# A change to a kernel

A Trainium2 kernel in raw Bass. Each change is traced through the code before it is run; then its result is given, and at the end why.

## The inputs

From the reference program:

~~~python
kernel_name = 'mk_xattn_ffn_d2_seqx_r4_d69b72'
~~~

The reference program's inputs, by name, type and shape:

~~~text
x: float32 [2, 512, 1024]
ctx_4096: float32 [2, 1024, 1024]
mask_SxS2_bk0: bool [512, 1024]
L0_xattn_w_q: float32 [1024, 1024]
L0_xattn_w_k: float32 [256, 1024]
L0_xattn_w_v: float32 [256, 1024]
L0_xattn_w_out: float32 [1024, 1024]
L0_ffn_W_base: float32 [1024, 1024]
L0_ffn_b_base: float32 [1024]
L0_ffn_enc0: float32 [32, 1024]
L0_ffn_enc1: float32 [8, 1024]
L0_ffn_coefs0: float32 [3, 1024, 32]
L0_ffn_coefs1: float32 [3, 1024, 8]
L0_ffn_mask0: bool [3, 1024, 32]
L0_ffn_mask1: bool [3, 1024, 8]
L1_xattn_x1_scale: float32 [1]
L1_xattn_x1_zp: float32 [1]
L1_xattn_x2_scale: float32 [1]
L1_xattn_x2_zp: float32 [1]
L1_ffn_W_res: float32 [16, 1024]
L1_ffn_W_pre: float32 [4, 1024]
L1_ffn_W_post: float32 [4, 1024]
L1_ffn_H_res_base: float32 [4, 4]
L1_ffn_H_pre_base: float32 [4]
L1_ffn_H_post_base: float32 [4]
L1_ffn_gate: float32 [1]
L1_ffn_W_branch: float32 [256, 256]
~~~

## The kernel

This version passes the check below. Parts that the changes do not touch are left out, as marked.

~~~python
from contextlib import ExitStack
import numpy as np
import concourse.bass as bass
import concourse.mybir as mybir
F32 = mybir.dt.float32
F32R = mybir.dt.float32r
BF16 = mybir.dt.bfloat16
U8 = mybir.dt.uint8
ALU = mybir.AluOpType
ACT = mybir.ActivationFunctionType
AX = mybir.AxisListType
ds = bass.ds
P = 128
B, S, D = 2, 512, 1024
S2 = 1024
TOK = B * S
# ... lines 17 to 20 left out
BG = B * GROUPS
KVT = GROUPS * DH // P
QT = S // P
NK = S2 // P
HALF = 512
MASKED = 3.3895313892515355e38
LN_EPS = 1e-5
QMIN, QMAX, QMID = 0.0, 255.0, 128.0
# ... lines 29 to 45 left out
class Handover:
    def __init__(self, nc, right, stack):
# ... lines 48 to 53 left out
        self.Vs = self.XTh[:, 6, 0:2 * NK * DH].bitcast(F32).rearrange("p (u k d) -> p u k d", u=2, k=NK)
# ... lines 55 to 60 left out
    def store_last(self, sp, KHd, KLd):
        rows, cols = slice((B * KVT - 1) * P, B * KVT * P), slice(HALF, S2)
        sp.dma_start(KHd[rows, cols], self.oh[:, 1, :].bitcast(F32)).then_inc(self.stored[1], 16)
        sp.dma_start(KLd[rows, cols], self.ol[:, 1, :].bitcast(F32)).then_inc(self.stored[1], 16)
# ... lines 65 to 74 left out
def stage_a(nc, ident, hand, x, ctx_in, ctxT, mask, w_q, w_k, w_v, quant, QHd, QLd, KHd, KLd, Vd, Q2d):
    with ExitStack() as stack:
        def sb(name, shape, dt=F32):
            return stack.enter_context(nc.sbuf_tensor(name, shape, dt))
        def sem(name):
            return stack.enter_context(nc.semaphore(name))
# ... lines 81 to 86 left out
        vst = [XS[:, r:r + 2, :].rearrange("p a n -> p (a n)").rearrange("p (g k d) -> p g k d", g=GROUPS, k=NK)
# ... lines 88 to 91 left out
        q2 = sb("a_q2", [P, 2, D], BF16)
# ... lines 93 to 100 left out
        psT = stack.enter_context(nc.psum_tensor("a_psT", [P, 2, KT, P], F32))
# ... lines 102 to 169 left out
        def _(sp):
# ... lines 171 to 174 left out
            def load_first_w(w, cols):
                src, r = weights(w)
                done = w_first[w] if cols is PART[0] else w_in[w]
                sp.dma_start(wst[:, w, cols], src[r * P:(r + 1) * P, cols]).then_inc(done, 16)
# ... lines 179 to 191 left out
            def store_q2(c):
                sp.wait_ge(q_step, c * 2 + 5)
                sp.dma_start(Q2d[c * P:(c + 1) * P, :], q2[:, c % 2, :]).then_inc(q2_stored[c % 2], 16)
            def store(m):
# ... lines 196 to 200 left out
                else:
                    b = int(m >= M_K1)
                    rows = slice(b * GROUPS * DH + r * P, b * GROUPS * DH + (r + 1) * P)
                    cols = slice(m % 2 * HALF, (m % 2 + 1) * HALF)
                    hi_dst, lo_dst = KHd[rows, cols], KLd[rows, cols]
# ... lines 206 to 268 left out
        def _(pe):
            def turn(src, s):
                for k in range(KT):
                    last = pe.transpose(psT[:, s % 2, k, :], src[:, k * P:(k + 1) * P], ident[:])
# ... lines 273 to 290 left out
            def product(m, mh, ml):
                w, cols = m // 2, slice(m % 2 * HALF, (m % 2 + 1) * HALF)
                pe.wait_ge(w_split, tile_parts(w))
                pe.wait_ge(mm_free, m + 1)
                for k in range(KT):
                    for a, b in ((WTh, mh), (WTh, ml), (WTl, mh)):
                        last = pe.matmul(psM[:, m % 4, :], a[:, w % 2, k, :], b[:, k, cols],
# ... lines 298 to 349 left out
        def _(act):
# ... lines 351 to 375 left out
            def tokens_hi(t):
                act.wait_ge(turned, t + 1)
                act.activation(XTh[:, :, t * P:(t + 1) * P], psT[:, t % 2, :, :], ACT.Copy).then_inc(x_hi, 1)
# ... lines 379 to 430 left out
        def _(dve):
# ... lines 432 to 449 left out
            def tokens_lo(t):
                dve.wait_ge(x_hi, t + 1)
                c = slice(t * P, (t + 1) * P)
                lo_part(XTl[:, :, c], XTh[:, :, c], psT[:, t % 2, :, :], x_split)
# ... lines 454 to 459 left out
            def norm_scales(t):
# ... lines 461 to 464 left out
                dve.scalar_tensor_tensor(out=nmr[:, c], in0=mv[:, t, 0:1], scalar=-1.0, in1=rstd[:, c],
                                         op0=ALU.mult, op1=ALU.mult).then_inc(scales_ready, 1)
            def store_lo(m):
                dve.wait_ge(mm_hi, store_index(m) + 1)
                dve.scalar_tensor_tensor(out=ol[:, m % 2, :], in0=psM[:, m % 4, :],
                                         scalar=inv_root if M_Q <= m < M_K1 else 1.0,
                                         in1=oh[:, m % 2, :].bitcast(F32), op0=ALU.mult,
# ... lines 472 to 479 left out
            def quantise(c):
# ... lines 481 to 486 left out
                dve.tensor_scalar(q2[:, u, :], qy[:, u, :], ROUND, -(ROUND + QMID), ALU.add, ALU.add
# ... lines 488 to 555 left out
        def _(pool):
            identity(pool, ident, setup)
            pool.memset(eps[:], LN_EPS).then_inc(setup, 1)
            for t in range(NT):
# ... lines 560 to 565 left out
                pool.tensor_scalar(xn[:, t % 2, :], XS[:, t, :], rstd[:, t:t + 1], nmr[:, t:t + 1],
                                   ALU.mult, ALU.add).then_inc(xn_ready, 1)
            pool.wait_ge(par_ready, 1)
            pool.wait_ge(v_stored, 16)
            for c in range(2 * NK):
                pool.wait_ge(q_in[c % 2], 16 * (c // 2 + 1))
                pool.wait_ge(q_step, c * 2 + 1)
                pool.tensor_scalar(qy[:, c % 2, :], cst[:, c % 2, :], qinv[:, 0:1], qs[:, 1:2], ALU.mult, ALU.add
                                   ).then_inc(q_scaled, 1)
class LastUnit:
    def __init__(self, stack, nc):
        def sem(name):
            return stack.enter_context(nc.semaphore(name))
# ... lines 579 to 585 left out
    def take(self, PT, Vs, rec, wide, sums, Os, AOs, psO, one):
        self.PT, self.Vs, self.rec, self.wide, self.sums, self.Os, self.AOs, self.psO, self.one = (
            PT, Vs, rec, wide, sums, Os, AOs, psO, one)
    def weigh(self, pe, kts):
        UQ = 2 * P
        pe.wait_ge(self.kept[kts[0] // (NK // 2)], BG * QT * HPG)
        for kt in kts:
            for h in range(HPG):
                last = pe.matmul(self.psO[h * DH:(h + 1) * DH, 1, UQ:2 * UQ], self.Vs[:, 1, kt, :],
                                 self.PT[:, 1, kt, h, :], start=(kt == 0), stop=(kt == NK - 1))
        if kts[-1] == NK - 1:
# ... lines 597 to 607 left out
    def reciprocals(self, dve):
        dve.reciprocal(self.rec[:, 1, :], self.sums[:, 1, :]).then_inc(self.rec_ready, 1)
    def spread_out(self, pool, u):
        n = QT * HPG
        pool.tensor_tensor(self.wide.rearrange("p t (h d) -> p (t h) d", d=DH),
                           self.rec[:, u, :].unsqueeze(2).to_broadcast([P, n, DH]),
                           self.one.unsqueeze(2).to_broadcast([P, n, DH]), ALU.mult).then_inc(self.rec_ready, 1)
# ... lines 615 to 617 left out
    def normalise(self, dve):
        dve.wait_ge(self.spread_done, BG)
        dve.wait_ge(self.stored[1], 16 * (BG // 2))
        dve.tensor_tensor(self.AOs[:, 1, :], self.psO[:, 1, :], self.Os[:], ALU.mult).then_inc(self.AO_ready, 1)
# ... lines 622 to 627 left out
def stage_b(nc, ident, hand, QHd, QLd, KHd, KLd, Vd, AOd, early, start_early_loads, end):
    with ExitStack() as stack:
        def sb(name, shape, dt=F32):
            return stack.enter_context(nc.sbuf_tensor(name, shape, dt))
        def sem(name):
            return stack.enter_context(nc.semaphore(name))
        STEPS = QT * HPG
        BODY = 2 * STEPS
        UNIT = 2 * HPG
        UQ = 2 * P
        assert UNIT == NK
        PR = 4
        PARTS = (slice(0, NK // 2), slice(NK // 2, NK))
        mins = sb("b_mins", [P, 4])
        sums = sb("b_sums", [P, 2, STEPS])
# ... lines 643 to 651 left out
        PT = sb("b_PT", [P, 2, NK, HPG, UQ])
        psS = stack.enter_context(nc.psum_tensor("b_psS", [P, 2, S2], F32))
        psT = stack.enter_context(nc.psum_tensor("b_psT", [P, NK, P], F32))
        psO = stack.enter_context(nc.psum_tensor("b_psO", [P, 2, S], F32))
        end.take(PT, Vs, rec, wide, sums, Os, AOs, psO, one)
# ... lines 657 to 671 left out
        def _(sp):
# ... lines 673 to 677 left out
            for u in range(2):
                sp.wait_ge(hand.stored[u], 32 * (KT + B * KVT))
                sp.wait_ge(hand.q2_stored[u], 16 * NK)
            sp.wait_ge(hand.v_stored, 16 * B)
# ... lines 682 to 694 left out
        def _(pe):
# ... lines 696 to 704 left out
            def weigh(it, k, first=False):
# ... lines 706 to 711 left out
                cols = slice(unit % 2 * UQ, (unit % 2 + 1) * UQ)
                for h in range(HPG):
                    last = pe.matmul(psO[h * DH:(h + 1) * DH, u, cols], Vs[:, u, kt, :], PT[:, unit % 2, kt, h, :],
                                     start=(kt == 0), stop=(kt == NK - 1))
                if kt == NK - 1:
# ... lines 717 to 723 left out
            def turn(it, k, first):
                pe.wait_ge(probs, it * BODY + (k + 1))
                for f in range(2):
                    if not (first and k == 0):
                        pe.wait_ge(kept[f], it * BODY + k)
                    for kt in range(NK)[PARTS[f]]:
                        last_t = pe.transpose(psT[:, kt, :], Pr[:, k % PR, kt * P:(kt + 1) * P], ident[:])
# ... lines 731 to 757 left out
        def _(act):
            def exponentials(it, k, first=False):
                if first and k == 1:
                    act.wait_ge(hand.v_stored, 16 * B)
# ... lines 762 to 769 left out
                act.activation(Pr[:, k % PR, :], Sc[:, k % 4, :], ACT.Exp, bias=mins[:, k % 4:k % 4 + 1], scale=-1.0,
                               accum_out=sums[:, u, j:j + 1]).then_inc(probs, 1)
            def keep(it, k, first=False):
# ... lines 773 to 776 left out
                act.copy(PT[:, (k // UNIT) % 2, PARTS[0], k % HPG, queries(k)], psT[:, PARTS[0], :]).then_inc(kept[0], 1)
# ... lines 778 to 799 left out
        def _(dve):
            def mask_min(it, k, first=False):
# ... lines 802 to 808 left out
                dve.tensor_tensor_reduce(out=Sc[:, k % 4, :], in0=psS[:, k % 2, :], in1=mbias[:, qt, :], scale=1.0,
                                         scalar=3.4e38, op0=ALU.add, op1=ALU.min,
                                         accum_out=mins[:, k % 4:k % 4 + 1]).then_inc(masked, 1)
            def keep(it, k, first=False):
# ... lines 813 to 816 left out
                dve.tensor_copy(PT[:, (k // UNIT) % 2, PARTS[1], k % HPG, queries(k)], psT[:, PARTS[1], :]
                                ).then_inc(kept[1], 1)
            def reciprocals(bg, u):
                dve.wait_ge(probs, (bg + 1) * STEPS)
                dve.reciprocal(rec[:, u, :], sums[:, u, :]).then_inc(rec_ready, 1)
            def normalise(bg, u, stores):
# ... lines 823 to 826 left out
                dve.tensor_tensor(AOs[:, u, :], psO[:, u, :], Os[:], ALU.mult).then_inc(AO_ready, 1)
# ... lines 828 to 842 left out
            dve.tensor_scalar(mbias[:, 0, HALF:], mk8[:, 0, HALF:], -MASKED, MASKED, ALU.mult, ALU.add
# ... lines 844 to 852 left out
        def _(pool):
            pool.wait_ge(hand.mask_in, 16)
            pool.tensor_scalar(mbias[:, 0, 0:HALF], mk8[:, 0, 0:HALF], -MASKED, MASKED, ALU.mult, ALU.add
                               ).then_inc(mbias_first, 1)
            for qt in range(1, QT):
                pool.tensor_scalar(mbias[:, qt, :], mk8[:, qt, :], -MASKED, MASKED, ALU.mult, ALU.add
                                   ).then_inc(gp_ready, 1)
            for u in range(2):
                pool.wait_ge(hand.stored[u], 32 * (KT + B * KVT))
# ... lines 862 to 890 left out
class QuantLoads:
    def __init__(self, nc, stack, right):
        self.WOh = right.enter_context(nc.sbuf_tensor("WOh", [P, KT, D], F32R, side="right"))
        self.q2 = self.WOh[:].bitcast(BF16).rearrange("p k (a n) -> p (k a) n", a=2)
        self.par = stack.enter_context(nc.sbuf_tensor("d_par", [P, 4], F32))
        self.par_in = stack.enter_context(nc.semaphore("d_par_in"))
        self.q2_in = [stack.enter_context(nc.semaphore(f"d_q2in{b}")) for b in range(B)]
    def start(self, sp, quant, Q2d):
        for i in range(4):
            sp.dma_start(self.par[:, i:i + 1], quant[i].partition_broadcast(P)).then_inc(self.par_in, 16)
        for b in range(B):
            rows = Q2d[b * S2:(b + 1) * S2, :].rearrange("(k p) n -> p k n", p=P)
            sp.dma_start(self.q2[:, b * NK:(b + 1) * NK, :], rows).then_inc(self.q2_in[b], 16)
class TailLoads:
    NL = STREAMS * STREAMS + 2 * STREAMS
    def __init__(self, nc, stack, at):
        def sb(name, shape, offset):
            return nc.alloc_sbuf_tensor_at(name, shape, F32, offset=at + offset)
        KB = 1024
        self.wn = sb("e_wn", [self.NL, D], 0)
        self.wb = sb("e_wb", [P, CH // P, CH], 4 * KB)
        self.base = sb("e_base", [P, self.NL], 6 * KB)
        self.gt = sb("e_gate", [P, 1], 6 * KB + 4 * self.NL)
        self.w_in = stack.enter_context(nc.semaphore("e_w_in"))
        self.par_in = stack.enter_context(nc.semaphore("e_par_in"))
    def start(self, sp, W_res, W_pre, W_post, H_res_base, H_pre_base, H_post_base, gate, W_branch):
        NR, NL, base = STREAMS * STREAMS, self.NL, self.base
        sp.dma_start(self.wn[0:NR, :], W_res).then_inc(self.w_in, 16)
        sp.dma_start(self.wn[NR:NR + STREAMS, :], W_pre).then_inc(self.w_in, 16)
        sp.dma_start(self.wn[NR + STREAMS:NL, :], W_post).then_inc(self.w_in, 16)
        sp.dma_start(self.wb[:], W_branch.rearrange("(k p) n -> p k n", p=P)).then_inc(self.par_in, 16)
        sp.dma_start(base[:, 0:NR], H_res_base.rearrange("i j -> (i j)").partition_broadcast(P)
                     ).then_inc(self.par_in, 16)
        sp.dma_start(base[:, NR:NR + STREAMS], H_pre_base.partition_broadcast(P)).then_inc(self.par_in, 16)
        sp.dma_start(base[:, NR + STREAMS:NL], H_post_base.partition_broadcast(P)).then_inc(self.par_in, 16)
        sp.dma_start(self.gt[:], gate.partition_broadcast(P)).then_inc(self.par_in, 16)
class Streams:
    def __init__(self, nc, stack):
        def sb(name, shape):
            return stack.enter_context(nc.sbuf_tensor(name, shape, F32))
        self.rstd, self.nmr, self.meansq = sb("rstd", [P, NT]), sb("nmr", [P, NT]), sb("meansq", [P, NT])
        self.rowterm = sb("rowterm", [P, NT])
        self.gate_exp = sb("gate_exp", [P, 1])
        self.LG = sb("logits", [P, NT, TailLoads.NL])
        self.XN = nc.alloc_sbuf_tensor_at("XN", [P, NT, D], F32, offset=nc.sbuf_base)
def stage_cd(nc, ident, XR, streams, right, early, late, tail_in, x, W_base, b_base, AOd, quant, Q2d, enc0, enc1, coefs0, coefs1, mask0,
            mask1, fourier, end, sems):
    with ExitStack() as stack:
        def sb(name, shape, dt=F32):
            return stack.enter_context(nc.sbuf_tensor(name, shape, dt))
        def sem(name):
            return stack.enter_context(nc.semaphore(name))
        def sb_right(name, shape):
            return stack.enter_context(nc.sbuf_tensor(name, shape, F32R, side="right"))
        rstd, nmr, meansq, rowterm, LG, XN = (streams.rstd, streams.nmr, streams.meansq, streams.rowterm, streams.LG,
                                              streams.XN)
        WOh, WOl = late.WOh, right.enter_context(nc.sbuf_tensor("WOl", [P, KT, D], F32R, side="right"))
        freed, KB = nc.sbuf_top, 1024
        colterm = nc.alloc_sbuf_tensor_at("d_colterm", [P, B, D], F32, offset=freed)
        y = nc.alloc_sbuf_tensor_at("d_y", [P, 2, D], F32, offset=freed + 8 * KB)
        q1 = nc.alloc_sbuf_tensor_at("d_q1", [P, 2, D], BF16, offset=freed + 16 * KB)
        q1T = nc.alloc_sbuf_tensor_at("d_q1T", [P, 2, KT, P], BF16, offset=freed + 20 * KB)
        tail = TailLoads(nc, sems, freed + 24 * KB)
        Lh, Ll = sb_right("c_Lh", [P, 2, KT, P]), sb_right("c_Ll", [P, 2, KT, P])
        WEh, WEl = sb("WEh", [P, KT, D], F32R), sb("WEl", [P, KT, D], F32R)
        top = nc.sbuf_base
        fr = nc.alloc_sbuf_tensor_at("c_fr", [P, KT, D], F32, offset=top - KT * D * 4)
# ... lines 958 to 964 stand in the diff
        st = sb("c_st", [P, 12])
        mv = sb("c_mv", [P, 2])
        sd = sb("c_sd", [P, 1])
        eps = sb("c_eps", [P, 1])
        NL = TailLoads.NL
        NR = STREAMS * STREAMS
        COLS = 4
        PAD = P // COLS
        LG_GROUPS = ((0, QT), (QT, NT - 2), (NT - 2, NT))
        xT = nc.alloc_sbuf_tensor_at("d_xT", [P, KT, S], F32, offset=top - 4 * D * 4)
        lt = nc.alloc_sbuf_tensor_at("d_lt", [P, TOK], F32, offset=top - 5 * D * 4)
        wT = sb("d_wT", [P, KT, PAD])
        q2, par, q2_in, par_in = late.q2, late.par, late.q2_in, late.par_in
        identb = sb("d_identb", [P, P], BF16)
        rowsum = sb("d_rowsum", [P, NT])
        inv1 = sb("d_inv1", [P, 1])
        s12 = sb("d_s12", [P, 1])
        dd = sb("d_dd", [P, 2])
        sd12 = sb("d_sd12", [P, 2])
        kdd = sb("d_kdd", [P, 1])
        qscale = sb("d_qscale", [P, NT])
        qbias = sb("d_qbias", [P, NT])
        moments = sb("d_moments", [P, NT, 2])
        sds = sb("d_sds", [P, NT])
# ... lines 989 to 994 stand in the diff
        c_shift = sb("d_c_shift", [P, NT])
        c_term = sb("d_c_term", [P, NT, NL])
        psM = stack.enter_context(nc.psum_tensor("c_psM", [P, 2, D], F32))
        psT = stack.enter_context(nc.psum_tensor("c_psT", [P, 1, KT, P], F32))
        psB32 = stack.enter_context(nc.psum_tensor("d_psB", [P, HALF], F32))
        psB = psB32[:].bitcast(BF16).rearrange("p (k n) -> p k n", k=KT)
        psL = stack.enter_context(nc.psum_tensor("d_psL", [P, HALF], F32))
        logits_ps = (psL[:], psL[:], psM[:, 1, 0:HALF])
        turned_ps = (psB32[:], psL[:], psM[:, 1, HALF:D])
        setup = sem("c_setup")
        low = sem("c_low")
        T_done = sem("c_Tdone")
        T_step = sem("c_Tstep")
        T_split = sem("c_Tsplit")
        stacks_in = sem("c_stacks")
        x_in = [sem("c_x_first"), sem("c_x_rest")]
        bias_in = sem("c_bias_in")
        low_in = sem("c_low_in")
        fr_in = sem("c_fr_in")
        wo_in, w_in, ao_in = early.wo_in, early.w_in, early.ao_in
        wo_hi = sem("c_wo_hi")
        wo_split = sem("c_wo_split")
        Et_ready = sem("c_Et")
        lowrank = sem("c_lowrank")
        w_added = sem("c_w_added")
        we_hi = sem("c_we_hi")
        we_split = sem("c_we_split")
        op_hi = sem("c_op_hi")
        op_split = sem("c_op_split")
        mm_done = sem("c_mm")
        added = sem("c_added")
        ln = sem("c_ln")
        std_ready = sem("c_std")
        norm_par = sem("c_normpar")
        waited = sem("c_waited")
        normed = sem("c_normed")
        xn_turned = sem("c_xnturned")
        biased = sem("c_biased")
        sum_operands = sem("d_sum_operands")
        quant_setup = sem("d_quant_setup")
        quant_par = sem("d_quant_par")
        summed = sem("d_summed")
        col_ready = sem("d_col")
        scaled = sem("d_scaled")
        clipped = sem("d_clipped")
        offset = sem("d_offset")
        q_turned = sem("d_turned")
        q_kept = sem("d_kept")
        corrected = sem("d_corrected")
        q_done = sem("d_mm")
        resid = sem("d_resid")
        q_stats = sem("d_stats")
        q_moments = sem("d_moments_ready")
        q_std = sem("d_std")
        q_inverse = sem("d_inverse")
# ... lines 1050 to 1078 left out
        def psX(t):
            return psM[:, 0, :].rearrange("p (k n) -> p k n", k=KT) if t == NT - 1 else psT[:, 0, :, :]
# ... lines 1081 to 1135 left out
        def _(pe):
            def turn(dst_slot, rows, done):
                for k in range(KT):
                    last = pe.transpose(psT[:, dst_slot, k, :], rows[:, k * P:(k + 1) * P], ident[:])
                last.then_inc(done, 1)
            def layer(n, u, w_hi, w_lo, count):
# ... lines 1142 to 1144 left out
                cols = slice(n * HALF, (n + 1) * HALF)
                for k in range(KT):
                    for i, (a, w) in enumerate(((Lh, w_hi), (Lh, w_lo), (Ll, w_hi))):
                        last = pe.matmul(psM[:, u, cols], a[:, u, k, :], w[:, k, cols],
# ... lines 1149 to 1151 left out
            def first_layer():
                for k in range(KT):
                    pe.wait_ge(wo_split, k + 2)
                    if k == FIRST:
                        pe.wait_ge(op_split, 1)
                    for i, (a, w) in enumerate(((Lh, WOh), (Lh, WOl), (Ll, WOh))):
                        for n in range(2):
                            cols = slice(n * HALF, (n + 1) * HALF)
                            last = pe.matmul(psM[:, 0, cols], a[:, 0, k, :], w[:, k, cols],
                                             start=(k == 0 and i == 0), stop=(k == KT - 1 and i == 2))
                    if k == SPREAD_AT:
                        end.spread(pe, ident)
                last.then_inc(mm_done, 1)
            def low_product():
                pe.wait_ge(fr_in, 16)
                pe.wait_ge(low, 5)
                for t in range(KT):
                    for n in range(2):
                        cols = slice(n * HALF, (n + 1) * HALF)
                        last = pe.matmul(psT[64 * n:64 * n + RANK, 0].rearrange("p k n -> p (k n)")[:, cols],
                                         ws[:, t, :], fr[:, t, cols], start=(t == 0), stop=(t == KT - 1))
                last.then_inc(T_done, 1)
            def update(t):
                pe.wait_ge(Et_ready, t + 1)
                pe.wait_ge(w_added, t)
                for n in range(2):
                    cols = slice(n * (KT // 2), (n + 1) * (KT // 2))
                    mm = pe.matmul(psT[:, 0, cols, :].rearrange("p k n -> p (k n)"), Et[:, t % 2, :],
                                   TS[:, n * HALF:(n + 1) * HALF], start=True, stop=True)
                mm.then_inc(lowrank, 1)
            end.weigh(pe, range(2, NK // 2))
            end.weigh(pe, range(NK // 2, NK))
            first_layer()
            for t in range(1, NT):
                layer(0, t % 2, WOh, WOl, t + 1)
                if t in MID:
                    update(MID[t])
                if t == LAST:
                    pe.wait_ge(normed, 1)
                    pe.wait_ge(w_added, NT)
                    turn(0, src[:, 0, :], xn_turned)
                layer(1, t % 2, WOh, WOl, t + 1)
                if t == T_TILE:
                    low_product()
                if t in END:
                    update(END[t])
            pe.wait_ge(we_split, NT)
            def ffn_body(j, last):
                for u in range(2):
                    t = j * 2 + u
                    if not (last and u == 1):
                        pe.wait_ge(normed, t + 2)
                        pe.wait_ge(op_split, t + (NT + 1))
                        turn(0, src[:, 1 - u, :], xn_turned)
                    for n in range(2):
# ... lines 1207 to 1218 stand in the diff
                pe.wait_ge(offset, t + 1)
                if t >= 1:
                    pe.wait_ge(q_kept, t)
                for k in range(KT):
                    last = pe.transpose(psB[:, k, :], q1[:, t % 2, k * P:(k + 1) * P], identb[:])
                last.then_inc(q_turned, 1)
            def product_q(t):
                pe.wait_ge(q_kept, t + 1)
                if t < 2:
                    pe.wait_ge(added, 2 * NT + t + 1)
                else:
                    pe.wait_ge(resid, t - 1)
                for n in range(2):
                    cols = slice(n * HALF, (n + 1) * HALF)
                    for k in range(KT):
                        mm = pe.matmul(psM[:, t % 2, cols], q1T[:, t % 2, k, :], q2[:, t // QT * NK + k, cols],
                                       start=(k == 0), stop=(k == KT - 1))
                mm.then_inc(q_done, 1)
            def turn_weights():
                pe.wait_ge(tail.w_in, 48)
                pe.wait_ge(col_ready, B)
                for k in range(KT):
                    last = pe.transpose(psT[:, 0, k, 0:NL], tail.wn[:, k * P:(k + 1) * P], ident[0:NL, 0:NL])
                last.then_inc(w_turned, 1)
            def sum_weights():
                pe.wait_ge(w_kept, 4)
                pe.matmul(psL[:, 0:NL], ones32[:], wred[:], start=True, stop=True).then_inc(col_sums, 1)
            def turn_x(t):
                pe.wait_ge(resid, t + 1)
                if t == 0:
                    pe.wait_ge(w_kept, 4)
                elif t < NT - 1:
                    pe.wait_ge(x_kept, t)
                for k in range(KT):
                    last = pe.transpose(psX(t)[:, k, :], XR[:, t, k * P:(k + 1) * P], ident[:])
                last.then_inc(x_turned, 1)
            def logits(g):
                a, z = LG_GROUPS[g]
                pe.wait_ge(x_kept, z)
                if g == 0:
                    pe.wait_ge(col_sums, 2)
                elif g == 1:
                    pe.wait_ge(logits_kept, 1)
                elif g == 2:
                    pe.wait_ge(x_kept_low, 1)
                    pe.wait_ge(resid, NT)
                first = a % QT * P
                for i in range(KT // COLS):
                    for q in range(COLS):
                        k = q * (KT // COLS) + i
                        last = pe.matmul(logits_ps[g][q * PAD:(q + 1) * PAD, 0:(z - a) * P], wT[:, k, :],
                                         xT[:, k, first:first + (z - a) * P], start=(i == 0), stop=(i == KT // COLS - 1))
                last.then_inc(logits_mm, 1)
            def turn_logits(g):
                a, z = LG_GROUPS[g]
# ... lines 1274 to 1311 left out
        def _(act):
# ... lines 1313 to 1323 left out
            def norm_hi(u, count, mm_count):
                act.wait_ge(xn_turned, count)
                act.wait_ge(mm_done, mm_count)
                act.activation(Lh[:, u, :, :], psT[:, 0, :, :], ACT.Copy).then_inc(op_hi, 1)
# ... lines 1328 to 1347 left out
            for i in range(1, NT):
# ... lines 1349 to 1354 left out
                else:
                    act.wait_ge(T_done, 1)
                    for n in range(2):
                        cols = slice(n * HALF, (n + 1) * HALF)
                        act.activation(T32[:, cols], psT[64 * n:64 * n + RANK, 0].rearrange("p k n -> p (k n)")[:, cols],
# ... lines 1360 to 1379 left out
            def scale_y(t):
                act.wait_ge(quant_par, t + 1)
                if t >= 2:
                    act.wait_ge(offset, t - 1)
                act.activation(y[:, t % 2, :], XR[:, t, :], ACT.Relu, bias=qbias[:, t:t + 1], scale=qscale[:, t:t + 1]
                               ).then_inc(scaled, 1)
            def take_off(t):
# ... lines 1387 to 1389 left out
                act.activation(q1[:, t % 2, :], y[:, t % 2, :], ACT.Copy, bias=-(ROUND + QMID),
                               accum_out=rowsum[:, t:t + 1]).then_inc(offset, 1)
# ... lines 1392 to 1444 left out
        def _(dve):
# ... lines 1446 to 1450 left out
            def coefficients():
                dve.wait_ge(low_in, 16 * LOW_DMAS)
                dve.tensor_tensor(c0, c0, m0, ALU.mult)
                dve.tensor_tensor(c1, c1, m1, ALU.mult).then_inc(low, 1)
                dve.wait_ge(low, 1)
                for i, (c, r0, r1) in enumerate(((c0, 0, R0), (c1, R0, RANK))):
                    cv = c.rearrange("p e (t r) -> p e t r", t=KT)
                    dve.tensor_tensor(ws[:, :, r0:r1], cv[:, 0], cv[:, 1], ALU.add).then_inc(low, 1)
                    dve.wait_ge(low, 2 + 2 * i)
                    dve.tensor_tensor(ws[:, :, r0:r1], ws[:, :, r0:r1], cv[:, 2], ALU.add).then_inc(low, 1)
# ... lines 1461 to 1465 left out
            def norm_lo(u, count):
                lo_part(Ll[:, u, :, :], psT[:, 0, :, :], Lh[:, u, :, :], op_hi, count, op_split)
            def residual(t, u, tiles_before):
# ... lines 1469 to 1472 left out
                dve.tensor_tensor(row, row, psM[:, u, :], ALU.add).then_inc(added, 1)
# ... lines 1474 to 1483 left out
                dve.scalar_tensor_tensor(out=nmr[:, ds(t, 1)], in0=mv[:, 0:1], scalar=-1.0, in1=rstd[:, ds(t, 1)],
                                         op0=ALU.mult, op1=ALU.mult).then_inc(norm_par, 1)
                if tiles_before:
                    dve.tensor_tensor(qscale[:, ds(t, 1)], rstd[:, ds(t, 1)], inv1[:], ALU.mult)
                    dve.wait_ge(norm_par, t + (NT + 1))
                    dve.scalar_tensor_tensor(out=qbias[:, ds(t, 1)], in0=nmr[:, ds(t, 1)], scalar=inv1[:, 0:1],
                                             in1=par[:, 1:2], op0=ALU.mult, op1=ALU.add).then_inc(quant_par, 1)
            def encoder_columns(t):
                dve.tensor_copy(Et[:, t % 2, :], ES[:, t * P:(t + 1) * P].bitcast(F32)).then_inc(Et_ready, 1)
            def add_update(t):
# ... lines 1494 to 1496 left out
                dve.tensor_tensor(rows, psT[:, 0, :, :], rows, ALU.add).then_inc(w_added, 1)
# ... lines 1498 to 1500 left out
                lo_part(row_tile(WEl, t), wst[:, t % 2, :], row_tile(WEh, t), we_hi, t + 1, we_split)
            end.reciprocals(dve)
            lo_part(Ll[:, 0, 0:FIRST, :].rearrange("p k n -> p (k n)"), src[:, 0, 0:FIRST * P],
                    Lh[:, 0, 0:FIRST, :].rearrange("p k n -> p (k n)"), wo_hi, 1, wo_split)
            for k in range(KT):
                lo_part(WOl[:, k, :], XR[:, k, :], WOh[:, k, :], wo_hi, k + 2, wo_split)
                if k == FIRST - 1:
                    lo_part(Ll[:, 0, FIRST:, :].rearrange("p k n -> p (k n)"), src[:, 0, FIRST * P:],
                            Lh[:, 0, FIRST:, :].rearrange("p k n -> p (k n)"), op_hi, 1, op_split)
                if k == NORMALISE_AT:
                    end.normalise(dve)
            attention_lo(1)
            end.wait_stores(dve)
            coefficients()
            dve.wait_ge(x_in[0], 16)
            for i in range(1, NT):
                if i - 1 in END:
                    add_update(END[i - 1])
                if i == 2:
                    dve.wait_ge(x_in[1], 16)
                residual(i - 1, (i - 1) % 2, 0)
                if i == T_TILE + 1:
                    lo_part(lo_rows[0:RANK, 0, :], T32, hi_rows[0:RANK, 0, :], T_step, 3, T_split)
                if i + 1 < NT:
                    attention_lo(i + 1)
                if i - 1 in END:
                    weights_lo(END[i - 1])
                if i == T_TILE + 1:
                    dve.wait_ge(stacks_in, 16 * 6)
                    encoder_columns(0)
                    encoder_columns(1)
                if i in MID:
                    add_update(MID[i])
                    weights_lo(MID[i])
            def quant_parameters():
                dve.tensor_copy(identb[:], ident[:]).then_inc(quant_setup, 1)
                dve.wait_ge(par_in, 64)
                dve.reciprocal(inv1[:], par[:, 0:1]).then_inc(quant_setup, 1)
                dve.tensor_tensor(s12[:], par[:, 0:1], par[:, 2:3], ALU.mult).then_inc(quant_setup, 1)
                dve.tensor_scalar(dd[:], par[:, 1:4:2], -1.0, QMID, ALU.mult, ALU.add).then_inc(quant_setup, 1)
                dve.wait_ge(quant_setup, 4)
                dve.tensor_scalar(sd12[:], dd[:], s12[:, 0:1], None, ALU.mult).then_inc(quant_setup, 1)
                dve.wait_ge(quant_setup, 5)
                dve.tensor_scalar(kdd[:], sd12[:, 0:1], dd[:, 1:2], float(D), ALU.mult, ALU.mult).then_inc(quant_setup, 1)
                dve.wait_ge(quant_setup, 6)
            norm_lo(0, NT + 1)
            residual(LAST, LAST % 2, 0)
            quant_parameters()
            def ffn_body(j, last):
                for u in range(2):
                    t = j * 2 + u
                    if not (last and u == 1):
                        norm_lo(1 - u, t + (NT + 2))
                    if j > 0:
                        sum_parts(j - 1, u)
                    residual(t, u, NT)
# ... lines 1557 to 1564 stand in the diff
            def column_term(b):
                dve.wait_ge(summed, b + 1)
                dve.tensor_scalar(colterm[:, b, :], psT[:, 0, :, :].rearrange("p k n -> p (k n)"), sd12[:, 0:1],
                                  kdd[:, 0:1], ALU.mult, ALU.add).then_inc(col_ready, 1)
            def combine(t):
                row = XR[:, t, :]
                dve.wait_ge(corrected, t + 1)
                dve.wait_ge(q_done, t + 1)
                dve.scalar_tensor_tensor(out=row, in0=psM[:, t % 2, :], scalar=s12[:, 0:1], in1=row, op0=ALU.mult,
                                         op1=ALU.add).then_inc(resid, 1)
                dve.wait_ge(resid, t + 1)
                dve.bn_stats(st[:, 0:6], row[:, 0:HALF])
                dve.bn_stats(st[:, 6:12], row[:, HALF:D]).then_inc(q_stats, 1)
                dve.wait_ge(q_stats, t + 1)
                dve.bn_aggr(moments[:, t, :], st[:]).then_inc(q_moments, 1)
            def token_factors():
                dve.wait_ge(q_std, 1)
                dve.reciprocal(c_scale[:], rms[:]).then_inc(q_inverse, 1)
                dve.wait_ge(q_inverse, 1)
                dve.scalar_tensor_tensor(out=c_shift[:], in0=moments[:, :, 0], scalar=-1.0, in1=c_scale[:],
                                         op0=ALU.mult, op1=ALU.mult).then_inc(q_inverse, 1)
                dve.wait_ge(q_inverse, 2)
                dve.tensor_tensor(c_term[:], c_shift[:].unsqueeze(2).to_broadcast([P, NT, NL]),
                                  wsum[:].unsqueeze(1).to_broadcast([P, NT, NL]), ALU.mult).then_inc(q_inverse, 1)
                dve.wait_ge(q_inverse, 3)
                dve.wait_ge(quant_par, NT + 1)
                dve.tensor_tensor(c_term[:], c_term[:], tail.base[:].unsqueeze(1).to_broadcast([P, NT, NL]), ALU.add
                                  ).then_inc(q_inverse, 1)
            def norm_factors():
                dve.wait_ge(q_std, 2)
                dve.reciprocal(rstd[:], sds[:]).then_inc(q_inverse, 1)
                dve.wait_ge(q_inverse, 5)
                dve.scalar_tensor_tensor(out=nmr[:], in0=moments[:, :, 0], scalar=-1.0, in1=rstd[:],
                                         op0=ALU.mult, op1=ALU.mult)
            def place_logits(g, steps):
                a, z = LG_GROUPS[g]
                dve.wait_ge(logits_ready, steps)
                for t in range(a, z):
                    dve.scalar_tensor_tensor(out=LG[:, t, :], in0=LG[:, t, :], scalar=c_scale[:, t:t + 1],
                                             in1=c_term[:, t, :], op0=ALU.mult, op1=ALU.add)
            def sum_logits(g):
                a, z = LG_GROUPS[g]
                dve.wait_ge(logits_turned, g + 1)
                parts = turned_ps[g][:, 0:(z - a) * P].rearrange("p (q c n) -> p q n c", c=COLS, n=PAD)[:, :, 0:NL, :]
                dve.tensor_reduce(LG[:, a:z, :], parts, AX.X, ALU.add).then_inc(logits_ready, 1)
            for j in range(NT // 2 - 1):
                ffn_body(j, False)
            norm_lo(1, 2 * NT)
            for t in range(3):
                clip(t)
            residual(LAST - 1, 0, NT)
            column_term(0)
            column_term(1)
            residual(LAST, 1, NT)
            dve.memset(wT[:, :, NL:PAD], 0.0).then_inc(w_kept, 1)
            dve.wait_ge(w_turned, 1)
            dve.tensor_scalar(wT[:, :, 0:NR], psT[:, 0, :, 0:NR], 1.0 / SINK_TAU, None, ALU.mult).then_inc(w_kept, 1)
            dve.tensor_copy(wT[:, :, NR:NL], psT[:, 0, :, NR:NL]).then_inc(w_kept, 1)
            dve.wait_ge(w_kept, 3)
            dve.tensor_reduce(wred[:], wT[:, :, 0:NL].rearrange("p k n -> p n k"), AX.X, ALU.add).then_inc(w_kept, 1)
            clip(3)
            for t in range(NT):
                combine(t)
                if t + 4 < NT:
                    clip(t + 4)
                if t == 3:
                    dve.wait_ge(col_sums, 1)
                    dve.tensor_copy(wsum[:], psL[:, 0:NL]).then_inc(col_sums, 1)
            dve.wait_ge(x_turned, NT)
            dve.tensor_copy(xT[:, KT // 2:KT, slot(NT - 1)], psX(NT - 1)[:, KT // 2:KT, :]).then_inc(x_kept_low, 1)
            sum_logits(0)
            token_factors()
            dve.tensor_scalar(rowterm[:], rowsum[:], sd12[:, 1:2], None, ALU.mult)
            dve.wait_ge(q_inverse, 4)
            place_logits(0, 1)
            sum_logits(1)
            place_logits(1, 2)
            norm_factors()
            sum_logits(2)
            place_logits(2, 3)
        @block.gpsimd
        def _(pool):
            end.widen(pool)
            pool.wait_ge(end.weighed, BG * 2)
# ... lines 1649 to 1654 stand in the diff
                pool.wait_ge(normed, t + 1)
                pool.tensor_tensor(row, row, wst[:, 0, :], ALU.add).then_inc(biased, 1)
            for t in range(NT):
                pool.wait_ge(scaled, t + 1)
                pool.wait_ge(col_ready, t // QT + 1)
                if t >= NT - 2:
                    pool.wait_ge(added, 2 * NT + (t - NT + 3))
                if t >= 3:
                    pool.wait_ge(q_done, t - 1)
                pool.tensor_tensor(XR[:, t, :], XR[:, t, :], colterm[:, t // QT, :], ALU.add).then_inc(corrected, 1)
                if t == 2:
                    pool.wait_ge(tail.par_in, 80)
                    pool.tensor_scalar(tail.base[:, 0:NR], tail.base[:, 0:NR], 1.0 / SINK_TAU, None, ALU.mult
                                       ).then_inc(quant_par, 1)
        return tail
def stage_e(nc, ident, XR, streams, tail, out):
    with ExitStack() as stack:
        def sb(name, shape, dt=F32):
            return stack.enter_context(nc.sbuf_tensor(name, shape, dt))
        def sem(name):
            return stack.enter_context(nc.semaphore(name))
        NL = tail.NL
        NR = STREAMS * STREAMS
        PER_LOOP, LOOPS = 7, (1, 3, 3)
        assert 1 + PER_LOOP * sum(LOOPS) == SINK_ITERS
        CHAINS = 2
        CHT = CH // P
        wb, base, gt, par_in = tail.wb, tail.base, tail.gt, tail.par_in
        LG, XN, rowterm, rstd, nmr = streams.LG, streams.XN, streams.rowterm, streams.rstd, streams.nmr
        sb("e_below", [P, NT, D])
        MIX = 2 * STREAMS
        gi = sb("e_gi", [P, STREAMS, STREAMS])
        lift = sb("e_lift", [P, 2])
        soft2 = sb("e_soft2", [P, NT, 2, 2])
        mx = sb("e_mx", [P, NT, 2])
        hp = sb("e_hp", [P, NT, 2 * STREAMS])
        sums = sb("e_sums", [P, 2 * NT + 1])
        hinv = sb("e_hinv", [P, 2 * NT + 1])
        hs = sums[:, 0:2 * NT].rearrange("p (t g n) -> p t g n", g=2, n=1)
        gp = hinv[:, 2 * NT:2 * NT + 1]
        Z = sb("e_Z", [P, NT, STREAMS, STREAMS])
        zx = sb("e_zx", [P, NT, STREAMS])
        zc = sb("e_zc", [P, NT, STREAMS])
        E0 = sb("e_E0", [P, NT, STREAMS, STREAMS])
        M = sb("e_M", [P, NT, STREAMS, STREAMS])
        MT = sb("e_MT", [P, NT, STREAMS, STREAMS])
        T = sb("e_T", [P, NT, STREAMS, STREAMS])
        ra = sb("e_ra", [P, NT, STREAMS])
        cb = sb("e_cb", [P, NT, STREAMS])
        H = sb("e_H", [P, NT, NR])
        xpT = sb("e_xpT", [P, 2, CHT, P])
        yp = sb("e_yp", [P, 2, D])
        dp = sb("e_dp", [P, 2, STREAMS, P])
        dg = sb("e_dg", [P, 2, STREAMS, 2, P])
        psT = stack.enter_context(nc.psum_tensor("e_psT", [P, 2, KT, P], F32))
# ... lines 1710 to 1713 left out
        psZ = [psT[:, t // 2, t % 2 * 4:t % 2 * 4 + 4, :].rearrange("p k n -> p (k n)") for t in range(4)] + \
# ... lines 1715 to 1737 left out
        def psD(u):
            return psT[:, u, :, :].rearrange("p k n -> p (k n)")
# ... lines 1740 to 1863 left out
        def _(dve):
# ... lines 1865 to 1869 left out
            dve.tensor_reduce(zx[:], Zl, AX.X, ALU.max).then_inc(lg, 1)
# ... lines 1871 to 1874 left out
            dve.tensor_reduce(zc[:], Z[:].rearrange(by_col), AX.X, ALU.max).then_inc(lg, 1)
# ... lines 1876 to 1879 left out
            dve.tensor_reduce(zx[:], E0[:], AX.X, ALU.add).then_inc(lg, 1)
            dve.wait_ge(lg, 5)
            dve.reciprocal(ra[:], zx[:]).then_inc(lg, 1)
            dve.tensor_reduce(mx[:], LG[:, :, NR:NL].rearrange("p t (g n) -> p t g n", g=2), AX.X, ALU.max
# ... lines 1884 to 1888 left out
            def times(n, axis, factor, out, src):
                for c, g in groups:
                    f = factor[:, g, :].unsqueeze(axis).to_broadcast([P, g.stop - g.start, STREAMS, STREAMS])
                    dve.wait_ge(chain, n + c)
                    dve.tensor_tensor(out[:, g], src[:, g], f, ALU.mult).then_inc(chain, 1)
            def inverse_sum(n, out):
                for c, g in groups:
                    dve.wait_ge(chain, n + c)
                    dve.tensor_reduce(zx[:, g, :], T[:, g], AX.X, ALU.add).then_inc(chain, 1)
# ... lines 1898 to 1920 left out
            dve.reciprocal(hinv[:], sums[:]).then_inc(lg, 1)
            iterations(LOOPS[1], n)
            times(n, 3, ra, M, M)
            for c, g in groups:
                dve.wait_ge(chain, n + CHAINS + c)
                dve.tensor_scalar(cb[:, g, :], cb[:, g, :], float(np.exp(LIFT)), None, ALU.mult).then_inc(chain, 1)
# ... lines 1927 to 1941 left out
            dve.scalar_tensor_tensor(out=Hv, in0=Tf, scalar=gp,
                                     in1=gi[:].rearrange("p i j -> p (i j)").unsqueeze(1).to_broadcast([P, NT, NR]),
                                     op0=ALU.mult, op1=ALU.add).then_inc(sink, 1)
            dve.wait_ge(sink, LOOPS[2] + 1)
            def mix(t):
                dve.wait_ge(post_added, t + 1)
                rows = STREAMS - pe_rows(t)
                for n in range(STREAMS):
                    for i in range(rows):
# ... lines 1951 to 1954 left out
                        dve.scalar_tensor_tensor(out=r, in0=XN[:, t, n * CH:(n + 1) * CH], scalar=H[:, t, ij:ij + 1],
                                                 in1=r, op0=ALU.mult, op1=ALU.add).then_inc(mixed, 1)
# ... lines 1957 to 1959 left out
        def _(pool):
# ... lines 1961 to 1968 left out
            pool.tensor_scalar(sums[:, 2 * NT:2 * NT + 1], streams.gate_exp[:], 1.0, None, ALU.add
# ... lines 1970 to 1972 left out
            pool.tensor_tensor(soft2[:], hv[:, :, :, 0:2], hv[:, :, :, 2:4], ALU.add).then_inc(soft_step, 1)
            pool.wait_ge(soft_step, 2)
            pool.tensor_tensor(hs, soft2[:, :, :, 0:1], soft2[:, :, :, 1:2], ALU.add).then_inc(soft_step, 1)
            pool.wait_ge(lg, 8)
            pool.tensor_tensor(hv, hv, over_streams(hinv[:, 0:2 * NT].rearrange("p (t g) -> p t g", g=2)), ALU.mult).then_inc(soft_step, 1)
# ... lines 1978 to 1981 left out
            pool.tensor_scalar(gt[:], gp, -1.0, 1.0, ALU.mult, ALU.add).then_inc(gate_step, 1)
            pool.wait_ge(gate_step, 2)
            pool.wait_ge(setup, 4)
            pool.tensor_scalar(gi[:], gi[:], gt[:, 0:1], None, ALU.mult).then_inc(gate_step, 1)
# ... lines 1986 to 1997 left out
def feature_tiles(ctx):
    return ctx.reshape(B, S2, KT, P).transpose(0, 2, 3, 1).reshape(-1, S2)
def program(nc, x, ctx_in, ctxT, mask, w_q, w_k, w_v, w_out, W_base, b_base, enc0, enc1, coefs0, coefs1, mask0, mask1,
# ... lines 2001 to 2005 left out
    Vd = scratch("Vd", [BG, P, NK * DH], F32)
    Q2d = scratch("Q2d", [B * S2, D], BF16)
# ... lines 2008 to 2024 left out
def kernel(**inputs):
# ... lines 2026 to 2051 left out
    return result.results[0]["out_0"].reshape(B, S, D)
~~~

## The check

Each version is built for the chip and then run in the instruction-level simulator with its race detector on. The run must end, and the outputs must be finite and agree with the reference within bounds. A version can fail by a data race, a semaphore race, a deadlock, NaN or inf, wrong values, a read of memory that it has not written, or a refusal by the build. The simulator fills memory that was never written with NaN and refuses most reads of bytes that still belong to an earlier tile. The race detector takes semaphore waits and drains, with what follows from them, as order. Queue order serves between TensorE's matmuls and transposes, except in the row-tile case below; on another engine it does not order a compute instruction's write after an earlier compute instruction's read, whatever the distance. It also counts as data races, when nothing orders them, two engines on one PSUM bank and 32-partition quadrant, reads included; two matmuls from different row tiles of one tiling mode into one bank and quadrant; and two Pool instructions in which different Q7 cores both read or both write the same 16 partitions, the cores being counted from each operand's start partition. A wait on an engine's compute instruction covers its earlier compute instructions. Most reads of SBUF or PSUM bytes last written under another tensor's name are refused, padding included.

## Change 1, to the kernel above

~~~diff
--- before.py
+++ after.py
@@ -958,7 +958,7 @@
         lowr = nc.alloc_sbuf_tensor_at("c_lowr", [P, 4, D], F32, offset=top - (KT + 4) * D * 4)
         src = early.src
         wst = early.wst
-        qsum = nc.alloc_sbuf_tensor_at("d_qsum", [P, B, D], F32, offset=nc.sbuf_base)
+        qsum = nc.alloc_sbuf_tensor_at("d_qsum", [P, B, D], F32R, offset=nc.sbuf_base)
         TS = sb("c_TS", [3 * RANK, D], F32R)
         ES = sb("c_ES", [3 * RANK, D], F32R)
         Et = sb("c_Et", [3 * RANK, 2, P], F32R)
@@ -989,6 +989,7 @@
         rms = sb("d_rms", [P, NT])
         rms_eps = sb("d_rms_eps", [P, 1])
         ones32 = sb("d_ones32", [P, P])
+        ones_r = sb("d_ones_r", [P, P], F32R)
         wred = sb("d_wred", [P, NL])
         wsum = sb("d_wsum", [P, NL])
         c_scale = sb("d_c_scale", [P, NT])
@@ -1207,12 +1208,12 @@
                         layer(n, u, WEh, WEl, t + (NT + 1))
             def column_sums(b):
                 pe.wait_ge(q2_in[b], 16)
-                pe.wait_ge(sum_operands, 2 * (b + 1) + 1)
+                pe.wait_ge(sum_operands, 2 * (b + 1) + 2)
                 pe.wait_ge(op_split, 2 * NT)
                 pe.wait_ge(col_ready, b)
                 for n in range(2):
                     cols = slice(n * HALF, (n + 1) * HALF)
-                    last = pe.matmul(psT[:, 0, :, :].rearrange("p k n -> p (k n)")[:, cols], ones32[:],
+                    last = pe.matmul(psT[:, 0, :, :].rearrange("p k n -> p (k n)")[:, cols], ones_r[:],
                                      qsum[:, b, cols], start=True, stop=True)
                 last.then_inc(summed, 1)
             def turn_q(t):
@@ -1557,8 +1558,9 @@
             def sum_parts(b, n):
                 dve.wait_ge(q2_in[b], 16)
                 cols = slice(n * HALF, (n + 1) * HALF)
-                dve.tensor_reduce(qsum[:, b, cols], q2[:, b * NK:(b + 1) * NK, cols].rearrange("p k n -> p n k"), AX.X,
-                                  ALU.add).then_inc(sum_operands, 1)
+                with nc.allow_low_precision(reason="sums of NK integers of at most QMID are exact in this format"):
+                    dve.tensor_reduce(qsum[:, b, cols], q2[:, b * NK:(b + 1) * NK, cols].rearrange("p k n -> p n k"),
+                                      AX.X, ALU.add).then_inc(sum_operands, 1)
             def clip(t):
                 dve.wait_ge(scaled, t + 1)
                 dve.tensor_scalar(y[:, t % 2, :], y[:, t % 2, :], QMAX, ROUND, ALU.min, ALU.add).then_inc(clipped, 1)
@@ -1649,6 +1651,7 @@
             pool.memset(eps[:], LN_EPS).then_inc(setup, 1)
             pool.memset(rms_eps[:], RMS_EPS * LN_EPS)
             pool.memset(ones32[:], 1.0).then_inc(sum_operands, 1)
+            pool.memset(ones_r[:].bitcast(F32), 1.0).then_inc(sum_operands, 1)
             pool.wait_ge(bias_in, 16)
             with pool.Fori(0, NT) as t:
                 row = XR[:, ds(t, 1), :].rearrange("p a n -> p (a n)")
~~~

### Trace

1. The diff, hunk by hunk.
 - Hunk 1: `d_qsum` [P, B, D] changes dtype from F32 to F32R. The address (`nc.sbuf_base`) and size are the same.
 - Hunk 2: new stack tensor `ones_r` [P, P] F32R, 512 bytes per partition, placed after `ones32`.
 - Hunk 3: `column_sums` waits `sum_operands` for `2 * (b + 1) + 2` instead of `+ 1`. Its stationary operand becomes `ones_r`; output stays in `psT`.
 - Hunk 4: `sum_parts` is wrapped in `allow_low_precision`; the same reduce now writes F32R.
 - Hunk 5: the Pool adds a memset of `ones_r` through a float32 view, with one increment of `sum_operands`.

2. Numbers. NK = 1024/128 = 8. TOK = 1024; the loops give NT = 8 token tiles of 128. `qsum` holds 2 * 1024 * 4 = 8192 bytes per partition, and D in two halves gives 512 columns per matmul, one 2 KiB bank each.

3. Does the count on `sum_operands` still close? The Pool gives 2 increments, one per memset. On VectorE, `sum_parts(j - 1, u)` runs when `j > 0`. The loop `range(NT // 2 - 1)` gives j = 0, 1, 2. Trip j = 0 calls none; j = 1 calls (0,0) and (0,1); j = 2 calls (1,0) and (1,1). That is 4 increments, and the total is 6. `column_sums(0)` waits for 4 = 2 + 2; `column_sums(1)` waits for 6 = 2 + 4. Neither wait exceeds what arrives, so no deadlock comes from this count.

4. Could the wait for 4 be met by the wrong increments, such as one Pool increment and three from VectorE? That would need `sum_parts(1, 0)` to finish before the `ones_r` memset. The Pool issues both memsets before the `Fori` whose body adds the bias and increments `biased`. Each FFN-stage tile needs the row in `XR` after that addition: `residual(t, u, NT)` updates the same row in place. By j = 1, residuals of tiles 0 and 1 have been done. The exact `biased` wait lies in the omitted lines of `residual`, so it cannot be quoted. If it is there, it covers the Pool's earlier memsets under the stated rule. The extra memset sits between the old memset and `pool.wait_ge(bias_in, 16)`, thus on the same side of that handoff as the old one. The old target of 3 had the same ambiguity (three VectorE increments, zero Pool), and only this handoff could exclude it; the new memset inherits the same edge.

5. Who writes the bytes of `ones_r` before the matmul reads them? `pool.memset(ones_r[:].bitcast(F32), 1.0)` writes all 128 columns on all 128 partitions, through a view of the same tensor, so the name is right. The PE waits for 4, which includes this increment by step 4. No printed line writes `ones_r` again. Its 1.0 is a power of two, so its bit pattern carries no mantissa to lose in the reduced format.

6. Is the float32 memset a legal source for an F32R matmul operand? The memset itself targets SBUF from the Pool with a 4-byte dtype, which is legal. A builder could demand that every producer of an F32R operand write in F32R. The Trainium skill does not state such a rule. Printed code bitcasts F32R tensors for DMA and reads, for example `self.oh[:, 1, :].bitcast(F32)`, and copies `ES...bitcast(F32)` into F32R `Et`, which shows bitcast views are accepted but does not show a float32 compute write feeding a matmul. This stays as the open risk for a build refusal; no printed line turns it into a failure.

7. Do the matmul operands fit together? Stationary `ones_r[:]` is F32R [128, 128]; moving `qsum[:, b, cols]` is F32R [128, 512]; output is float32 in one bank. Both operands changed together, so no F32/F32R mixture is made. This is the same form as `layer`, where `Lh` and `w_hi` are F32R with 512 columns. No other printed line reads `qsum`.

8. Does the low-precision write change values? `q2` is made by adding `-(ROUND + QMID)` after rounding, giving integers from -128 to 127. A sum of 8 is at most 1024 in magnitude. Integers to 1024 need no more than 10 significant bits below 2^10, with 2^10 itself exact. The hi/lo splitting elsewhere implies F32R is coarser than float32, but a format that let these hi/lo products pass tight bounds keeps more than 10 bits. VectorE computes in FP32 internally and rounds only on the output write. The products are with 1.0 and PSUM accumulates in FP32: at most 1024 * 128 = 131072, exact. The column sums equal the former ones. The reduce over 8 elements writes an output of reduced type, a case a builder may guard; hunk 4 wraps precisely that call.

9. Is `ones32` still ordered for `sum_weights`? It reads `ones32` and `wred`. The PE has passed `sum_operands` >= 4, which includes the `ones32` memset, before reaching it; `turn_weights` waits `col_ready` for 2, after both column sums. `wred` is float32 and so is `ones32`, so this product has unmixed operands.

10. Does the aliasing of `qsum` change? It starts at `nc.sbuf_base` ahead of `TS` and `ES`, each 4096 bytes, and so lies over them. The size is 8192 bytes in either dtype. The writes still come in j >= 1, after `pe.wait_ge(we_split, NT)` gates the FFN layers, hence after the last `update` read `TS` and after `encoder_columns` read `ES`. Each half of `qsum` is fully written by the reduce before it is read, so no read lands on bytes under the `TS` name.

11. Does the 512-byte shift hurt? `wred`, `wsum`, `c_scale`, `c_shift` and `c_term` move up. `fr`, `xT`, `lt` and `lowr` hang from `top`, taken earlier, and do not move. The tail loads hang from `freed`, taken from the right side. The new memset comes after `pool.wait_ge(end.weighed, BG * 2)`, which orders it behind the PE's reads of `PT` and `Vs` in stage b. The placement of `Os` and `AOs` is not printed. The space total cannot be formed and the growth is small.

12. PSUM: `psT` keeps its waits `op_split` for 16 and `col_ready` for b, so column sums for b = 1 start only after `column_term(0)` has read the banks. No engine gains a new access there.

13. Weighing. Counts, values, dtypes and aliases close. The riskiest new access is the PE's read of `ones_r`, closed by the raised wait `2 * (b + 1) + 2` against the Pool's added increment. The residual doubts are a builder rule on float32 memsets feeding an F32R operand, and unprinted buffer placement. The forecast is a pass.

Verdict before the run: it passes the check (chance of passing: 71 in 100).

### Result

The version passed the check. It also gave the right result on a Trainium2 chip.

## Why change 1 passed

A near version failed with a data race:

~~~text
RaceCondition: Single-core race (core 0)
READ(d_ones32) without proper synchronization with prior op WRITE(d_ones32) which is Pool instruction #58, but this READ is only synchronized with Pool instructions through #54.
Prior Instruction I-7359 :  PL Memset out=[dt.float32@d_ones32_set:[[128, 128], [1, 128]]] mode=Const constant=1065353216  update:S[d_sum_operands]++1
[cut]
~~~

From that version to this one:

~~~diff
--- before.py
+++ after.py
@@ -1652,5 +1652,5 @@
             pool.memset(rms_eps[:], RMS_EPS * LN_EPS)
             pool.memset(ones32[:], 1.0).then_inc(sum_operands, 1)
-            pool.tensor_scalar(ones_r[:], ones32[:], 1.0, None, ALU.mult).then_inc(sum_operands, 1)
+            pool.memset(ones_r[:].bitcast(F32), 1.0).then_inc(sum_operands, 1)
             pool.wait_ge(bias_in, 16)
             with pool.Fori(0, NT) as t:
~~~

The easiest place to break was how the Pool fills `ones_r`. The passing line `pool.memset(ones_r[:].bitcast(F32), 1.0).then_inc(sum_operands, 1)` writes a constant and reads no tensor, so it needs nothing from the memset before it.

The near version used `pool.tensor_scalar(ones_r[:], ones32[:], 1.0, None, ALU.mult)` directly after `pool.memset(ones32[:], 1.0)`, with no wait between them. Its message names READ(d_ones32) against the write by Pool instruction #58, I-7359, with the reader synchronized only through #54. The increment on `d_sum_operands` was there, but the Pool did not wait on it. The deciding rule comes from the check: semaphore waits and drains give order, and Pool queue order does not. The Trainium skill's GPSIMD page warns of stale reads across different Q7 cores. Both operands here start at partition 0, so harm on a chip from this pair is unclear and not run.

The remaining read is on the PE. `column_sums` now waits for `2 * (b + 1) + 2`: 4, then 6, out of two Pool and four VectorE increments. The 4 could be met without the new memset unless the bias handoff comes first, and its wait in `residual` is not printed. The race-free pass agrees with such an edge.

The trace in hindsight. Steps 3 to 5 carried the forecast: 2 + 4 = 6 increments against waits of 4 and 6, and a full write of `ones_r` before the PE reads it. The trace never said that the memset needs no read of `ones32`, which is the point the near version shows; it covered the PE consumer but not the source operand of the new Pool instruction. Step 4 rested on the unprinted `biased` wait, step 8 partly on a guess about the width of the format, and step 11 on unprinted placement. The pass settles step 6's doubt: the build accepts a float32 memset feeding this F32R operand. It also shows that the values stayed within the bounds and that the layout raised no refusal.

To carry over. When an added Pool instruction fills a new constant, check whether it reads a tensor that the Pool has just written: such a read needs a semaphore wait or an explicit drain under this check, while a memset has no source to order.
